# Layer-1 softmax denominators: work divided anew between VectorE and GpSimd, one pair of ones-matmuls per head pair, and later inversion and output steps

A Trainium2 kernel in raw Bass, reviewed for correctness before it was run.

## The reference

~~~python
import numpy as np
import jax
import jax.numpy as jnp
def _softmax(x, axis=-1):
    return jax.nn.softmax(x, axis=axis)
def _gelu(x):
    return jax.nn.gelu(x, approximate=True)
def _silu(x):
    return jax.nn.silu(x)
def _sigmoid(x):
    return jax.nn.sigmoid(x)
def _layernorm(x, axis=-1, eps=1e-5):
    m = jnp.mean(x, axis=axis, keepdims=True)
    v = jnp.var(x, axis=axis, keepdims=True)
    return (x - m) / jnp.sqrt(v + eps)
def _scatter_add(tgt, idx, src, axis=0):
    return tgt.at[idx].add(src)
def _segment_sum(src, seg, n):
    return jax.ops.segment_sum(src, seg, n)
kernel_name = 'mk_adj_preln_d2_adj_512_3db684'
def setup_inputs(seed: int = 0):
    np.random.seed(seed)
    _w = jnp.asarray
    def _rec_inputs():
        import jax
        import jax.numpy as jnp
        _gk = jax.random.key(seed)
        x = -0.0005207 + 1.001 * jax.random.normal(jax.random.fold_in(_gk, 1), (4096, 512), jnp.float32)
        _w = (1.0 + jnp.arange(4096, dtype=jnp.float32)) ** -0.5
        _w = _w / _w.mean()
        _pij = jnp.clip(0.00195312 * _w[:, None] * _w[None, :], 0.0, 1.0)
        _a = jax.random.uniform(jax.random.fold_in(_gk, 2), (4096, 4096)) < _pij
        _a = jnp.logical_or(_a, jnp.eye(4096, dtype=bool))
        _af = _a.astype(jnp.float32)
        adj = _af
        return x, adj
    x, adj = _rec_inputs()
    def _L0_gnn_setup():
        import jax, jax.numpy as jnp
        import numpy as np
        N = 4096
        IN = 512
        H = 8
        D = 64
        EDGE_PROB = 0.01
        key = jax.random.key(seed)
        kx, ka, kw, ko, kd = jax.random.split(key, 5)
        x = jax.random.normal(kx, (N, IN), dtype=jnp.float32)
        adj = (jax.random.uniform(ka, (N, N)) < EDGE_PROB).astype(jnp.float32)
        adj = jnp.maximum(adj, jnp.eye(N, dtype=jnp.float32))
        W = jax.random.normal(kw, (H, IN, D), dtype=jnp.float32) * (1.0 / np.sqrt(IN))
        a_origin = jax.random.normal(ko, (H, D), dtype=jnp.float32) * 0.1
        a_dst = jax.random.normal(kd, (H, D), dtype=jnp.float32) * 0.1
        return {'x': x, 'adj': adj, 'W': W, 'a_origin': a_origin, 'a_dst': a_dst}
    _L0_gnn_all = _L0_gnn_setup()
    _L0_gnn_in = {k: v for k, v in _L0_gnn_all.items() if k in ('W', 'a_origin', 'a_dst', )}
    del _L0_gnn_all
    def _L1_gnn_setup():
        import jax, jax.numpy as jnp
        import numpy as np
        N = 4096
        INPUT_DIM = 512
        KEY_DIM = 64
        OUT_DIM = 512
        N_HEADS = 8
        def _xavier_normal(key, shape, gain):
            fan_in, fan_out = (shape[-2], shape[-1])
            std = gain * (2.0 / (fan_in + fan_out)) ** 0.5
            return jax.random.normal(key, shape, dtype=jnp.float32) * std
        key = jax.random.key(seed)
        kx, ka, kk, kq, kv, ko = jax.random.split(key, 6)
        gain = 2.0 ** 0.5
        node_matrix = jax.random.normal(kx, (N, INPUT_DIM), dtype=jnp.float32)
        adjacency_matrix = jax.random.randint(ka, (N, N), 0, 2).astype(jnp.float32)
        Wks = _xavier_normal(kk, (N_HEADS, INPUT_DIM, KEY_DIM), gain)
        Wqs = _xavier_normal(kq, (N_HEADS, INPUT_DIM, KEY_DIM), gain)
        Wvs = _xavier_normal(kv, (N_HEADS, INPUT_DIM, KEY_DIM), gain)
        Wo = _xavier_normal(ko, (N_HEADS, KEY_DIM, OUT_DIM), gain)
        return {'node_matrix': node_matrix, 'adjacency_matrix': adjacency_matrix, 'Wks': Wks, 'Wqs': Wqs, 'Wvs': Wvs, 'Wo': Wo}
    _L1_gnn_all = _L1_gnn_setup()
    _L1_gnn_in = {k: v for k, v in _L1_gnn_all.items() if k in ('Wks', 'Wqs', 'Wvs', 'Wo', )}
    del _L1_gnn_all
    return {
        "x": x,
        "adj": adj,
        "L0_gnn_W": _L0_gnn_in["W"],
        "L0_gnn_a_origin": _L0_gnn_in["a_origin"],
        "L0_gnn_a_dst": _L0_gnn_in["a_dst"],
        "L1_gnn_Wks": _L1_gnn_in["Wks"],
        "L1_gnn_Wqs": _L1_gnn_in["Wqs"],
        "L1_gnn_Wvs": _L1_gnn_in["Wvs"],
        "L1_gnn_Wo": _L1_gnn_in["Wo"],
    }
def reference(x, adj, L0_gnn_W, L0_gnn_a_origin, L0_gnn_a_dst, L1_gnn_Wks, L1_gnn_Wqs, L1_gnn_Wvs, L1_gnn_Wo):
    import jax
    import jax.numpy as jnp
    def _L0_gnn_ref(x, adj, W, a_origin, a_dst):
        import jax, jax.numpy as jnp
        import numpy as np
        N = 4096
        IN = 512
        H = 8
        D = 64
        EDGE_PROB = 0.01
        mx = jnp.einsum('nf,hfd->hnd', x, W)
        s_i = jnp.einsum('hnd,hd->hn', mx, a_origin)
        t_j = jnp.einsum('hnd,hd->hn', mx, a_dst)
        logits = s_i[:, :, None] + t_j[:, None, :]
        neg_inf = jnp.finfo(logits.dtype).min
        masked = jnp.where(adj[None] > 0, logits, neg_inf)
        attn = jax.nn.softmax(masked, axis=-1)
        out_h = jnp.einsum('hij,hjd->hid', attn, mx)
        return jnp.transpose(out_h, (1, 0, 2)).reshape(N, H * D)
    def _L1_gnn_ref(node_matrix, adjacency_matrix, Wks, Wqs, Wvs, Wo):
        import jax, jax.numpy as jnp
        import numpy as np
        N = 4096
        INPUT_DIM = 512
        KEY_DIM = 64
        OUT_DIM = 512
        N_HEADS = 8
        def _xavier_normal(key, shape, gain):
            fan_in, fan_out = (shape[-2], shape[-1])
            std = gain * (2.0 / (fan_in + fan_out)) ** 0.5
            return jax.random.normal(key, shape, dtype=jnp.float32) * std
        n = adjacency_matrix.shape[0]
        adj = jnp.maximum(adjacency_matrix, jnp.eye(n, dtype=adjacency_matrix.dtype))
        keys = jnp.einsum('nj,hjk->hnk', node_matrix, Wks)
        queries = jnp.einsum('nj,hjk->hnk', node_matrix, Wqs)
        values = jnp.einsum('nj,hjk->hnk', node_matrix, Wvs)
        key_dim = Wks.shape[-1]
        atts = jnp.einsum('hqk,hmk->hqm', queries, keys) / key_dim ** 0.5
        atts = atts - 1e+16 * (1.0 - adj)[None, :, :]
        atts = jax.nn.softmax(atts, axis=-1)
        return jnp.einsum('hqm,hmk,hko->qo', atts, values, Wo)
    h = jnp.maximum(_layernorm(x, axis=-1), 0.0)
    x = x + _L0_gnn_ref(h, adj, L0_gnn_W, L0_gnn_a_origin, L0_gnn_a_dst)
    h = jnp.maximum(_layernorm(x, axis=-1), 0.0)
    x = x + _L1_gnn_ref(h, adj, L1_gnn_Wks, L1_gnn_Wqs, L1_gnn_Wvs, L1_gnn_Wo)
    return x
_drawn_inputs = setup_inputs
def setup_inputs(seed=0):
    import zlib
    import numpy as np
    out = dict(_drawn_inputs(seed))
    spreads = {}
    factors = {}
    for name, (base, spread) in spreads.items():
        noise = np.random.default_rng([zlib.crc32(name.encode()), seed]).standard_normal(out[name].shape)
        drawn = base * np.exp(spread * noise) if base else spread * noise
        out[name] = jnp.asarray(drawn.astype(out[name].dtype))
    for name, factor in factors.items():
        out[name] = (out[name] * factor).astype(out[name].dtype)
    return out
~~~

## The kernel before

This version passed the check below.

Parts that the change does not touch are left out, as marked.

~~~python
import concourse.bass as bass
from concourse import mybir
from contextlib import ExitStack
F32 = mybir.dt.float32
BF16 = mybir.dt.bfloat16
FP16 = mybir.dt.float16
FP8 = mybir.dt.float8e4
U8 = mybir.dt.uint8
ALU = mybir.AluOpType
ACT = mybir.ActivationFunctionType
AX = mybir.AxisListType
RMAX = bass.bass_isa.ReduceOp.max
P = 128
N = 4096
D = 512
H = 8
HD = D // H
NT = N // P
FC = D // P
PAIRS = H // 2
BLK = 512
NB = N // BLK
TB = BLK // P
CH = 4
KC = NT // CH
CW = N // CH
EPS = 1e-5
HEADROOM0 = 60.0
NARROW = 9.0
MX_TOP = 32768.0
E_TOP = 16384.0
HEADROOM1 = 60.0
W_TOP = 64.0
EDGE = 2.0
SB = 3
PB = 4
SG = 8
KB = 1024
def graph_layers(nc, x, adj, w0, a_dst, wk, wq, wv, wo, out):
    ctx = ExitStack()
    with ctx:
        def sb(name, shape, dt):
            return ctx.enter_context(nc.sbuf_tensor(name, shape, dt))
        def sem(name):
            return ctx.enter_context(nc.semaphore(name))
        adjt_dram = nc.dram_tensor("adjt_dram", [NT, P, N], U8, kind="Internal").ap()
        x1_dram = nc.dram_tensor("x1_dram", [N, D], F32, kind="Internal").ap()
        w_dram = nc.dram_tensor("w_dram", [3, P, 2 * FC * D], FP16, kind="Internal").ap()
        q_dram = nc.dram_tensor("q_dram", [NB, 2, H, HD, BLK], FP16, kind="Internal").ap()
        nodes = sb("nodes", [P, NT, D], F32)
        wide = sb("wide", [P, 96 * KB // 4], F32)
        work = sb("work", [P, 45568 // 4], F32)
        def part(region, at, nbytes, dt):
            return region[:, at // 4:(at + nbytes) // 4].bitcast(dt)
        hta = part(wide, 0, 4 * KB, F32).rearrange("p (b c n) -> p b c n", b=2, c=FC)
        ha = part(wide, 4 * KB, 8 * KB, F32).rearrange("p (b n) -> p b n", b=TB)
# ... lines 57 to 67 left out
        erest = part(work, 42 * KB, KB, F32).rearrange("p (t h) -> p t h", t=NT)
        adjf = part(work, 0, 16 * KB, F32).rearrange("p (c n) -> p c n", c=CH)
        adjb = part(work, 16 * KB, 8 * KB, BF16).rearrange("p (c n) -> p c n", c=CH)
        adjt = part(work, 24 * KB, 8 * KB, FP8).rearrange("p (b n) -> p b n", b=2)
        adjt_bytes = part(work, 24 * KB, 8 * KB, U8).rearrange("p (b n) -> p b n", b=2)
        xt = part(work, 32 * KB, 4 * KB, F32).rearrange("p (b n) -> p b n", b=2)
        att0 = part(work, 36 * KB, 2 * KB, F32)
        wq_sb = part(work, 0, 8 * KB, FP16).rearrange("p (s c n) -> p s c n", s=2, c=FC)
        wk_sb = part(work, 8 * KB, 8 * KB, FP16).rearrange("p (s c n) -> p s c n", s=2, c=FC)
        wv_sb = part(work, 16 * KB, 8 * KB, FP16).rearrange("p (s c n) -> p s c n", s=2, c=FC)
        wo_sb = part(work, 24 * KB, 8 * KB, F32).rearrange("p (c n) -> p c n", c=FC)
        hd = part(work, 32 * KB, 4 * KB, F32).rearrange("p (b n) -> p b n", b=2)
        keys = part(wide, 0, 64 * KB, FP16).rearrange("p (h n) -> p h n", h=H)
        htd = part(wide, 64 * KB, 16 * KB, FP16).rearrange("p (b s c n) -> p b s c n", b=2, s=2, c=FC)
        hi = part(wide, 80 * KB, 4 * KB, FP16).rearrange("p (b n) -> p b n", b=4)
        lo = part(wide, 84 * KB, 4 * KB, FP16).rearrange("p (b n) -> p b n", b=4)
        sq = part(wide, 88 * KB, 2 * KB, BF16).rearrange("p (b n) -> p b n", b=2)
        norm_max = part(wide, 90 * KB, 4 * NB * 8, F32)
        mask = part(wide, 64 * KB, 16 * KB, U8).rearrange("p (t k n) -> p t k n", t=TB, k=NT)
        qs = part(wide, 80 * KB, 16 * KB, FP16).rearrange("p (r s h n) -> p r s h n", r=PAIRS, s=2, h=2)
        prob = part(work, 0, 16 * KB, F32).rearrange("p (b h n) -> p b h n", b=4, h=2)
        psums = part(work, 16 * KB, 8 * KB, F32).rearrange("p (b h n) -> p b h n", b=2, h=2)
        xo = part(work, 40 * KB, 4 * KB, F32).rearrange("p (b n) -> p b n", b=2)
        ot = part(work, 32 * KB, 8 * KB, F32).rearrange("p (r n) -> p r n", r=PAIRS)
        identf = sb("identf", [P, P], F32)
        identb = sb("identb", [P, P], BF16)
        headones = sb("headones", [P, P], BF16)
        onesf = sb("onesf", [P, P], F32)
        stats = sb("stats", [P, TB, 6], F32)
        mv = sb("mv", [P, NT, 2], F32)
        mv1 = sb("mv1", [P, 2, 2], F32)
        mva = sb("mva", [P, TB, 2], F32)
        std = sb("std", [P, NT], F32)
        rstd = sb("rstd", [P, NT], F32)
        nmr = sb("nmr", [P, NT], F32)
        small = sb("small", [P, 48], F32)
        ext = sb("ext", [P, 2 * H + 1], F32)
# ... lines 105 to 115 left out
        bank = [ctx.enter_context(nc.psum_tensor(f"bank{i}", [P, BLK], F32)) for i in range(6, 8)]
        score = [ctx.enter_context(nc.psum_tensor(f"score{i}", [P, 2, BLK], F32)) for i in range(SB)]
        bank = [sc[:, e, :] for sc in score for e in range(2)] + [b[:, :] for b in bank]
        AHEAD = 2
# ... lines 120 to 136 left out
        xt_in = [sem(f"xt_in{u}") for u in range(2)]
        adjt_out = [sem(f"adjt_out{u}") for u in range(2)]
        c_den, c_rden, c_att, c_x1, c_stat, c_aggr = (sem(n) for n in ("c_den", "c_rden", "c_att", "c_x1", "c_stat", "c_aggr"))
        x1_out, c_mv = sem("x1_out"), sem("c_mv")
        wq_in, wk_in, wv_in, wo_in = (sem(n) for n in ("wq_in", "wk_in", "wv_in", "wo_in"))
        w_in, w_out = sem("w_in"), sem("w_out")
        w_abs, w_max, w_inv, w_scale, w_hi, w_lo = (sem(n) for n in ("w_abs", "w_max", "w_inv", "w_scale", "w_hi", "w_lo"))
        d_ht_hi, d_alpha = sem("d_ht_hi"), sem("d_alpha")
        d_h, d_tr, d_ht, d_v, d_vout = (sem(n) for n in ("d_h", "d_tr", "d_ht", "d_v", "d_vout"))
        d_qk, d_hi, d_lo, d_sq, d_nrm, d_nmax = (sem(n) for n in ("d_qk", "d_hi", "d_lo", "d_sq", "d_nrm", "d_nmax"))
        hi_out = [sem(f"hi_out{b}") for b in range(4)]
        lo_out = [sem(f"lo_out{b}") for b in range(4)]
        d_nm2, d_nm2_all, d_sprod, d_root, d_shift = (sem(n) for n in ("d_nm2", "d_nm2_all", "d_sprod", "d_root", "d_shift"))
        q_in = [sem(f"q_in{r}") for r in range(PAIRS)]
        mask_in = [sem(f"mask_in{c}") for c in range(CH)]
        s_ready, s_exp, p_masked, pv_done, sum_done, den_done = (sem(n) for n in ("s_ready", "s_exp", "p_masked", "pv_done", "sum_done", "den_done"))
        pair_added = sem("pair_added")
        o_copied, rden_done, ot_done, wo_done, out_ready = (sem(n) for n in ("o_copied", "rden_done", "ot_done", "wo_done", "out_ready"))
        xo_in = [sem(f"xo_in{b}") for b in range(2)]
        out_stored = [sem(f"out_stored{b}") for b in range(2)]
        STEPS = PAIRS * NT
        GROUPS = STEPS // SG
        SUMS = SG - 2
        after = {13: 0, 18: 1, 23: 2, 28: 3}
        ring = []
        for k in range(STEPS):
            ring.append(("scores", k))
            if k in after:
                ring.append(("output", after[k]))
        assert len(ring) % SB == 0 and len(after) == TB
        def settled(engine):
            engine.sem_inc(waits_passed, 1)
        block = ctx.enter_context(nc.Block())
        @block.sync
        def _(sp):
            for b in range(4):
                sp.sem_inc(hi_out[b], 32)
                sp.sem_inc(lo_out[b], 32)
            for g in range(NB):
# ... lines 176 to 239 left out
            def store_qk(g, idx):
                b, pair = idx % 4, idx % PAIRS
                for what, done, credit, stored, half in ((hi, d_hi, 0, hi_out, 0), (lo, d_lo, 2, lo_out, 1)):
                    sp.wait_ge(done, credit + g * 8 + idx + 1)
                    settled(sp)
                    for e in range(2):
# ... lines 246 to 259 left out
            def load_q(qb, r):
                sp.wait_ge(s_ready, STEPS * qb + NT * (r + 1))
                settled(sp)
                for half in range(2):
# ... lines 264 to 267 left out
            def load_mask(qb, c):
                sp.wait_ge(p_masked, STEPS * qb + STEPS - NT + KC * (c + 1))
                settled(sp)
                sp.dma_start(mask[:, :, c * KC:(c + 1) * KC, :].rearrange("p t k n -> p t (k n)"),
# ... lines 272 to 308 left out
        def _(pool):
            nc.gpsimd.memset(identf[:, :], 0.0).then_inc(zeroed, 1)
            nc.gpsimd.memset(identb[:, :], 0.0).then_inc(zeroed, 1)
            nc.gpsimd.memset(onesf[:, :], 1.0).then_inc(consts_ready, 1)
            nc.gpsimd.memset(eps_c, EPS).then_inc(consts_ready, 1)
            nc.gpsimd.memset(esplit[:, :, 2, :], 0.0).then_inc(e_zero, 1)
            pool.wait_ge(zeroed, 2)
            for m in (identf, identb):
                nc.gpsimd.affine_select(out=m[:, :], in_=m[:, :], compare_op=ALU.not_equal, fill=1.0, base=0,
                                        pattern=[[-1, P]], channel_multiplier=1).then_inc(consts_ready, 1)
            pool.wait_ge(w_abs, 1)
            nc.gpsimd.partition_all_reduce(wmax_all, wmax, P, RMAX).then_inc(w_max, 1)
            pool.wait_ge(w_scale, 1)
            for m in range(3):
                nc.gpsimd.tensor_scalar(wf[:, m, :], wf[:, m, :], wscale[:, m:m + 1], None, ALU.mult).then_inc(w_abs, 1)
                pool.wait_ge(w_abs, m + 2)
                nc.gpsimd.tensor_copy(wsplit[:, m, 0, :], wf[:, m, :]).then_inc(w_hi, 1)
                pool.wait_ge(w_hi, m + 1)
                nc.gpsimd.tensor_tensor(wsplit[:, m, 1, :], wf[:, m, :], wsplit[:, m, 0, :], ALU.subtract).then_inc(w_lo, 1)
            pool.wait_ge(ext_done, 3)
            nc.gpsimd.partition_all_reduce(ext_all[:, :], ext[:, :], P, RMAX).then_inc(ext_all_done, 1)
            pool.sem_inc(d_sq, 4)
            with pool.Fori(0, NB) as g:
                for idx in range(8):
                    pool.wait_ge(d_hi, g * 8 + idx + 1)
                    pool.wait_ge(d_nrm, g * 8 + idx + 1)
                    nc.gpsimd.tensor_tensor(sq[:, idx % 2, :], hi[:, idx % 4, :], hi[:, idx % 4, :], ALU.mult).then_inc(d_sq, 1)
            pool.wait_ge(d_nm2, 2)
            nc.gpsimd.partition_all_reduce(nm2_all, nm2, P, RMAX).then_inc(d_nm2_all, 1)
            pool.sem_inc(sum_done, SUMS)
            with pool.Fori(0, NB) as qb:
                for k in range(STEPS):
                    b, g = k % SG, k // SG
                    if b < 2:
                        continue
                    pool.wait_ge(p_masked, STEPS * (qb + 1) + k + 1)
                    if b == 2:
                        pool.wait_ge(pair_added, GROUPS * qb + g + 1)
                    else:
                        pool.wait_ge(sum_done, SUMS * (GROUPS * qb + g + 1) + b - 2)
                    nc.gpsimd.tensor_tensor(psums[:, g % 2, :, :], psums[:, g % 2, :, :], prob[:, k % PB, :, :],
                                            ALU.add).then_inc(sum_done, 1)
        @block.scalar
        def _(act):
            act.wait_ge(consts_ready, 8)
            act.sem_inc(a_mx, 2)
            def std_a(g):
                act.wait_ge(aggr_done, TB * (g + 1))
                settled(act)
                nc.scalar.activation(std[:, bass.ds(g * TB, TB)], mv[:, bass.ds(g * TB, TB), 1], ACT.Sqrt, bias=eps_c).then_inc(std_done, 1)
            def norm_a(g, j):
                t = g * TB + j
                if j == 0:
                    act.wait_ge(nmr_done, g + 1)
                act.wait_ge(a_tr, t + 1)
                nc.scalar.activation(ha[:, j, :], nodes[:, bass.ds(t, 1), :].rearrange("p o d -> p (o d)"), ACT.Relu,
                                     bias=nmr[:, bass.ds(t, 1)], scale=rstd[:, bass.ds(t, 1)]).then_inc(a_h, 1)
            def block_a(g, more_stats, more):
                if more_stats:
                    std_a(g + AHEAD)
                for j in range(TB):
# ... lines 370 to 373 left out
                    settled(act)
                    nc.scalar.copy(nodes[:, bass.ds(t, 1), :].rearrange("p o d -> p (o d)"), bank[2 + j % 2]).then_inc(a_mx, 1)
            for g in range(AHEAD):
                std_a(g)
# ... lines 378 to 431 left out
            for j in range(TB):
                norm_tile(j, j)
            def project(g, last):
                for j in range(TB):
                    t = g * TB + j
# ... lines 437 to 442 left out
                for idx in range(8):
                    act.wait_ge(d_qk, 2 + g * 8 + idx + 1)
                    act.wait_ge(hi_out[idx % 4], 32 * (2 * g + idx // 4 + 1))
                    act.wait_ge(d_sq, g * 8 + idx + 1)
                    nc.scalar.copy(hi[:, idx % 4, :], bank[4 + idx % 2]).then_inc(d_hi, 1)
            with act.Fori(0, NB - 1) as g:
                project(g, False)
# ... lines 450 to 454 left out
            def copy_attention(qb, r):
                if r == 0:
                    act.wait_ge(wo_done, TB * qb)
                act.wait_ge(pv_done, PB + STEPS * qb + (r + 1) * NT)
                nc.scalar.copy(ot[:, r, :], bank[6]).then_inc(o_copied, 1)
            def exps(qb, first):
                for at, (kind, k) in enumerate(ring):
                    if kind == "output":
                        continue
                    act.wait_ge(s_ready, STEPS * (qb + 1) + k + 1)
                    sc = score[at % SB][:, :, :]
                    nc.scalar.activation(sc, sc, ACT.Exp, bias=neg_shift, scale=alpha).then_inc(s_exp, 1)
                    if k % NT == 1 and k > NT:
                        if k // NT == 1 and first:
                            act.wait_ge(pv_done, PB + NT)
                            nc.scalar.copy(ot[:, 0, :], bank[6]).then_inc(o_copied, 1)
                        else:
                            copy_attention(qb, k // NT - 1)
# ... lines 473 to 479 left out
        def _(dve):
            for e in range(2):
                for f in range(2):
                    nc.vector.memset(headones[e * HD:(e + 1) * HD, f * HD:(f + 1) * HD], float(e == f)).then_inc(consts_ready, 1)
            dve.sem_inc(a_ht, 2)
            dve.sem_inc(c_cast, CH)
# ... lines 486 to 507 left out
            def copy_ha(t, j):
                dve.wait_ge(a_tr, TB + t + 1)
                dve.wait_ge(a_mm, t + 1)
                nc.vector.tensor_copy(hta[:, j % 2, :, :], bank[j % 2].rearrange("p (c n) -> p c n", c=FC)).then_inc(a_ht, 1)
            def logits_a(t, j):
                dve.wait_ge(a_mx, 2 + t + 1)
                nc.vector.tensor_tensor(prod[:, j % 2, :], nodes[:, bass.ds(t, 1), :].rearrange("p o d -> p (o d)"),
                                        adst, ALU.mult).then_inc(a_prod, 1)
                nc.vector.tensor_reduce(mabs[:, bass.ds(t, 1)], nodes[:, bass.ds(t, 1), :].rearrange("p o d -> p (o d)"),
                                        AX.X, ALU.max, apply_absolute_value=True).then_inc(a_mabs, 1)
                dve.wait_ge(a_prod, t + 1)
                nc.vector.tensor_reduce(tall[:, bass.ds(t, 1), :].rearrange("p o h -> p (o h)"),
                                        prod[:, j % 2, :].rearrange("p (h d) -> p h d", h=H), AX.X, ALU.add).then_inc(a_t, 1)
            def block_a(g, more_stats, more):
                if more_stats:
# ... lines 523 to 546 left out
            dve.wait_ge(w_in, 16 * 3 * FC)
            nc.vector.tensor_reduce(wmax, wf, AX.X, ALU.max, apply_absolute_value=True).then_inc(w_abs, 1)
            with dve.Fori(2, 3) as g:
                block_a(g, True, True)
            dve.wait_ge(w_max, 1)
            nc.vector.tensor_scalar(wmax_all, wmax_all, 1e-12, None, ALU.max).then_inc(w_inv, 1)
            dve.wait_ge(w_inv, 1)
            nc.vector.reciprocal(wscale, wmax_all).then_inc(w_inv, 1)
# ... lines 555 to 570 left out
            t_by_head = tall.rearrange("p t h -> p h t")
            nc.vector.tensor_reduce(ext[:, 0:H], t_by_head, AX.X, ALU.max).then_inc(ext_done, 1)
            nc.vector.tensor_reduce(ext[:, H:2 * H], t_by_head, AX.X, ALU.min, negate=True).then_inc(ext_done, 1)
            nc.vector.tensor_reduce(ext[:, 2 * H:2 * H + 1], mabs[:, :], AX.X, ALU.max).then_inc(ext_done, 1)
            dve.wait_ge(ext_all_done, 1)
            nc.vector.tensor_tensor(tall, tall, ext_all[:, 0:H].rearrange("p (o h) -> p o h", o=1).broadcast_to([P, NT, H]),
                                    ALU.subtract).then_inc(b_seq, 1)
            nc.vector.tensor_tensor(range8, ext_all[:, 0:H], ext_all[:, H:2 * H], ALU.add).then_inc(b_seq, 1)
            dve.wait_ge(b_seq, 2)
            nc.vector.tensor_reduce(t_range, range8, AX.X, ALU.max).then_inc(b_seq, 1)
            dve.wait_ge(b_seq, 3)
            nc.vector.tensor_scalar(room_c, t_range, NARROW, HEADROOM0, ALU.is_gt, ALU.mult).then_inc(tsub_done, 1)
            nc.vector.tensor_scalar(wide_range[:, :], t_range, NARROW, None, ALU.is_gt).then_inc(b_flag, 1)
            nc.vector.tensor_scalar(mx_over, ext_all[:, 2 * H:2 * H + 1], 1e-24, 1.0 / MX_TOP, ALU.max, ALU.mult).then_inc(b_seq, 1)
            dve.wait_ge(b_seq, 4)
            nc.vector.reciprocal(mx_scale, mx_over).then_inc(b_seq, 1)
# ... lines 587 to 590 left out
            def weigh(g):
                v = nodes[:, g * TB:(g + 1) * TB, :].rearrange("p t (h d) -> p (t h) d", h=H)
                e = expt[:, g * TB:(g + 1) * TB, :].rearrange("p t (h o) -> p (t h) o", o=1).broadcast_to([P, TB * H, HD])
                nc.vector.scalar_tensor_tensor(out=v, in0=v, scalar=mx_scale, in1=e, op0=ALU.mult, op1=ALU.mult).then_inc(b_val, 1)
            def rest(g, high, out, done):
                nc.vector.tensor_tensor(out, nodes[:, g * TB:(g + 1) * TB, :], high[:, g * TB:(g + 1) * TB, 0, :],
                                        ALU.subtract).then_inc(done, 1)
            dve.wait_ge(b_seq, 6)
            dve.wait_ge(w_out, 16 * 3)
# ... lines 600 to 628 left out
            def finish_tile(t, u, i):
                dve.wait_ge(c_mm, 2 + t + 1)
                nc.vector.tensor_reduce(den8, bank[2 + u][:, 0:3 * H].rearrange("p (s h) -> p h s", s=3), AX.X, ALU.add).then_inc(c_den, 1)
                dve.wait_ge(c_den, t + 1)
                nc.vector.reciprocal(rden8, den8).then_inc(c_rden, 1)
# ... lines 634 to 641 left out
                row = nodes[:, bass.ds(t, 1), :].rearrange("p o d -> p (o d)")
                nc.vector.tensor_tensor(row, att0, xt[:, u, :], ALU.add).then_inc(c_x1, 1)
                dve.wait_ge(c_x1, 2 + t + 1)
                settled(dve)
# ... lines 646 to 671 left out
            def norms(g, idx):
                kind = 1 if idx < PAIRS else 0
                dve.wait_ge(d_nrm, 2 + g * 8 + idx + 1)
                nc.vector.tensor_reduce(norm_max[:, bass.ds(g * 8 + kind * PAIRS + idx % PAIRS, 1)],
                                        bank[6 + idx % 2], AX.X, ALU.max).then_inc(d_nmax, 1)
            def project(g, u, last):
                if not last:
                    for j in range(TB):
                        copy_ht(g + 1, j, 1 - u)
                for idx in range(8):
                    dve.wait_ge(d_hi, g * 8 + idx + 1)
                    dve.wait_ge(lo_out[idx % 4], 32 * (2 * g + idx // 4 + 1))
                    nc.vector.tensor_tensor(lo[:, idx % 4, :], bank[4 + idx % 2], hi[:, idx % 4, :], ALU.subtract).then_inc(d_lo, 1)
                    if idx >= 2:
                        norms(g, idx - 2)
# ... lines 687 to 691 left out
            project(NB - 2, 0, False)
            project(NB - 1, 1, True)
            dve.wait_ge(d_nmax, 2 + 8 * NB)
            for kind in range(2):
                nc.vector.tensor_reduce(nm2[:, kind:kind + 1],
                                        norm_max.rearrange("p (g k r) -> p k g r", g=NB, k=2)[:, kind, :, :],
                                        AX.XY, ALU.max).then_inc(d_nm2, 1)
            dve.wait_ge(d_nm2_all, 1)
            nc.vector.tensor_tensor(s_prod, nm2_all[:, 0:1], nm2_all[:, 1:2], ALU.mult).then_inc(d_sprod, 1)
            nc.vector.scalar_tensor_tensor(out=alpha, in0=wmax_all[:, 0:1], scalar=1.0 / (HD ** 0.5 * W_TOP * W_TOP),
                                           in1=wmax_all[:, 1:2], op0=ALU.mult, op1=ALU.mult).then_inc(d_alpha, 1)
            dve.wait_ge(d_alpha, 1)
            dve.wait_ge(d_root, 1)
            nc.vector.scalar_tensor_tensor(out=neg_shift, in0=s_root, scalar=-1.0, in1=alpha, op0=ALU.mult, op1=ALU.mult).then_inc(d_alpha, 1)
            dve.wait_ge(d_alpha, 2)
            nc.vector.tensor_scalar(neg_shift, neg_shift, HEADROOM1, 0.0, ALU.add, ALU.min).then_inc(d_shift, 1)
            dve.sem_inc(p_masked, STEPS)
            dve.sem_inc(ot_done, 1)
            def invert(qb, r, j):
                if j == 0:
                    dve.wait_ge(den_done, 2 + GROUPS * qb + (r + 1) * NT // SG)
                part_of = bank[7][:, j * P:(j + 1) * P]
                nc.vector.reciprocal(part_of, part_of).then_inc(rden_done, 1)
            def divide(qb, r):
                dve.wait_ge(rden_done, TB * (PAIRS * qb + r + 1))
                dve.wait_ge(o_copied, 1 + PAIRS * qb + r + 1)
                nc.vector.tensor_tensor(ot[:, r, :], ot[:, r, :], bank[7], ALU.mult).then_inc(ot_done, 1)
            def add_x1(qb, r, src):
                dve.wait_ge(wo_done, TB * qb + r + 1)
                dve.wait_ge(xo_in[r % 2], 16 * (2 * qb + r // 2 + 1))
                nc.vector.tensor_tensor(xo[:, r % 2, :], xo[:, r % 2, :], src, ALU.add).then_inc(out_ready, 1)
            def masks(qb, first):
                for at, (kind, k) in enumerate(ring):
                    if kind == "output":
                        if not first:
                            add_x1(qb - 1, k, score[at % SB][:, 0, :])
                        continue
                    r, kt = k // NT, k % NT
                    if r == 0 and kt % KC == 0:
                        dve.wait_ge(mask_in[kt // KC], 16 * (qb + 1))
                    dve.wait_ge(s_exp, STEPS * qb + k + 1)
                    dve.wait_ge(pv_done, STEPS * qb + k + 1)
                    g, b = (k - PB) // SG, (k - PB) % SG
                    if b < 2:
                        dve.wait_ge(pair_added, GROUPS * qb + g + 1)
                    else:
                        dve.wait_ge(sum_done, SUMS * (GROUPS * qb + g + 1) + b - 1)
                    nc.vector.tensor_tensor(prob[:, k % PB, :, :].rearrange("p h (t n) -> p h t n", t=TB),
                                            score[at % SB][:, :, :].rearrange("p h (t n) -> p h t n", t=TB),
                                            mask[:, :, kt, :].unsqueeze(1).broadcast_to([P, 2, TB, P]), ALU.mult).then_inc(p_masked, 1)
                    if k % SG == 1:
                        g = k // SG
                        dve.wait_ge(p_masked, STEPS * (qb + 1) + k + 1)
                        dve.wait_ge(den_done, GROUPS * qb + g + 1)
                        nc.vector.tensor_tensor(psums[:, g % 2, :, :], prob[:, (k - 1) % PB, :, :], prob[:, k % PB, :, :],
                                                ALU.add).then_inc(pair_added, 1)
                    if (r or not first) and kt in (4, 5, 6, 7, 8):
                        done = (qb, r - 1) if r else (qb - 1, PAIRS - 1)
                        if kt < 8:
                            invert(*done, kt - 4)
                        else:
                            divide(*done)
            masks(0, True)
            with dve.Fori(1, NB) as qb:
                masks(qb, False)
            for j in range(TB):
                invert(NB - 1, PAIRS - 1, j)
            divide(NB - 1, PAIRS - 1)
            for r in range(TB):
                add_x1(NB - 1, r, score[r % SB][:, 0, :])
        @block.tensor
        def _(pe):
            pe.wait_ge(consts_ready, 8)
            pe.sem_inc(a_tr, TB)
            pe.sem_inc(a_mm, 2)
            pe.sem_inc(c_tr, CH)
            pe.sem_inc(c_mm, 2)
            pe.sem_inc(d_tr, 2)
            pe.sem_inc(d_v, 2)
            pe.sem_inc(d_qk, 2)
            pe.sem_inc(d_nrm, 2)
            def transpose_a(t, j):
                pe.wait_ge(a_h, t + 1)
                pe.wait_ge(a_ht, t + 1)
                for c in range(FC):
                    last = nc.tensor.transpose(bank[j % 2][:, c * P:(c + 1) * P], ha[:, j % TB, c * P:(c + 1) * P], identf[:, :])
                last.then_inc(a_tr, 1)
            def block_a(g, more):
                for j in range(TB):
# ... lines 781 to 785 left out
                    for c in range(FC):
                        last = nc.tensor.matmul(bank[2 + j % 2], hta[:, j % 2, c, :], w0_sb[:, c, :], start=c == 0, stop=c == FC - 1)
                    last.then_inc(a_mm, 1)
            transpose_a(0, 0)
            transpose_a(1, 1)
# ... lines 791 to 794 left out
            def transpose_adj(n, c):
                pe.wait_ge(c_cast, CH + CH * n + c + 1)
                pe.wait_ge(c_adjt, CH * n + c + 1)
                for k in range(KC):
                    last = nc.tensor.transpose(bank[4 + c].bitcast(BF16)[:, k * P:(k + 1) * P], adjb[:, c, k * P:(k + 1) * P], identb[:, :])
                last.then_inc(c_tr, 1)
            for c in range(CH):
                transpose_adj(0, c)
            pe.wait_ge(e_low, 1)
            pe.wait_ge(e_zero, 1)
            def attend(t, u, last_tile, emx_parts, e_parts, parts):
                pe.wait_ge(c_acc, t + 1)
                for c in range(CH):
# ... lines 808 to 817 left out
                    if c == CH - 1:
                        last.then_inc(c_mm, 1)
                    if not last_tile:
                        transpose_adj(t + 1, c)
# ... lines 822 to 833 left out
            def transpose_d(g, j):
# ... lines 835 to 837 left out
                for c in range(FC):
                    last = nc.tensor.transpose(bank[j % 2][:, c * P:(c + 1) * P], hd[:, j % 2, c * P:(c + 1) * P], identf[:, :])
                last.then_inc(d_tr, 1)
            PRODUCTS = [(a, b, c) for c in range(FC) for a, b in ((0, 0), (0, 1), (1, 0))]
            def project(g, u, last_block):
                pe.wait_ge(d_ht, 2 + TB * (g + 1))
                for j in range(TB):
                    t = g * TB + j
                    pe.wait_ge(d_vout, t + 1)
                    for n, (hs, ws, c) in enumerate(PRODUCTS):
                        last = nc.tensor.matmul(bank[2 + j % 2], htd[:, u, hs, c, j * P:(j + 1) * P], wv_sb[:, ws, c, :],
                                                start=n == 0, stop=n == len(PRODUCTS) - 1)
                    last.then_inc(d_v, 1)
                    if not last_block:
                        transpose_d(g + 1, j)
                def norm(idx):
                    pe.wait_ge(d_sq, 4 + g * 8 + idx + 1)
                    pe.wait_ge(d_nmax, g * 8 + idx + 1)
                    nc.tensor.matmul(bank[6 + idx % 2], headones[:, :], sq[:, idx % 2, :], start=True, stop=True).then_inc(d_nrm, 1)
                for idx in range(8):
                    w = wk_sb if idx < PAIRS else wq_sb
                    pair = idx % PAIRS
                    pe.wait_ge(d_lo, g * 8 + idx + 1)
                    for n, (ws, hs, c) in enumerate(PRODUCTS):
                        last = nc.tensor.matmul(bank[4 + idx % 2], w[:, ws, c, pair * P:(pair + 1) * P], htd[:, u, hs, c, :],
                                                start=n == 0, stop=n == len(PRODUCTS) - 1)
                    last.then_inc(d_qk, 1)
                    if idx >= 2:
                        norm(idx - 2)
                norm(6)
                norm(7)
            for j in range(TB):
                transpose_d(0, j)
            for s in (wv_in, wk_in, wq_in):
                pe.wait_ge(s, 16)
            with pe.Fori(0, NB // 2 - 1) as i:
                project(2 * i, 0, False)
                project(2 * i + 1, 1, False)
            project(NB - 2, 0, False)
            project(NB - 1, 1, True)
            pe.sem_inc(s_ready, STEPS)
            pe.sem_inc(pv_done, PB)
            pe.sem_inc(den_done, 2)
            pe.wait_ge(d_vout, 2 + NT)
            pe.wait_ge(d_shift, 1)
            pe.wait_ge(wo_in, 16 * FC)
            def scores(qb, k, buf):
                r, kt = k // NT, k % NT
                if kt == 0:
                    pe.wait_ge(q_in[r], 64 * (qb + 1))
                for e in range(2):
                    for s in range(2):
                        last = nc.tensor.matmul(score[buf][:, e, :], keys[:, 2 * r + e, kt * P:(kt + 1) * P],
                                                qs[:, r, s, e, :], start=s == 0, stop=s == 1)
                last.then_inc(s_ready, 1)
            def output(qb, r, buf):
                pe.wait_ge(ot_done, 1 + PAIRS * (qb + 1))
                for c in range(PAIRS):
                    last = nc.tensor.matmul(score[buf][:, 0, :], ot[:, c, r * P:(r + 1) * P], wo_sb[:, c, :],
                                            start=c == 0, stop=c == PAIRS - 1)
                last.then_inc(wo_done, 1)
            def values(qb, k):
                r, kt = k // NT, k % NT
                if kt == 0:
                    pe.wait_ge(o_copied, PAIRS * qb + r + 1)
                pe.wait_ge(p_masked, STEPS * (qb + 1) + k + 1)
                for e in range(2):
                    last = nc.tensor.matmul(bank[6][e * HD:(e + 1) * HD, :],
                                            nodes[:, kt, (2 * r + e) * HD:(2 * r + e + 1) * HD],
                                            prob[:, k % PB, e, :], start=kt == 0, stop=kt == NT - 1)
                last.then_inc(pv_done, 1)
            def denominators(qb, g):
                r, first, last_group = g // (NT // SG), g % (NT // SG) == 0, (g + 1) % (NT // SG) == 0
                if first:
                    pe.wait_ge(ot_done, PAIRS * qb + r + 1)
                pe.wait_ge(sum_done, SUMS * (GROUPS * qb + g + 2))
                for e in range(2):
                    last = nc.tensor.matmul(bank[7][e * HD:(e + 1) * HD, :], onesf[:, 0:HD], psums[:, g % 2, e, :],
                                            start=first, stop=last_group)
                last.then_inc(den_done, 1)
            def attention(qb, first):
                for at in range(len(ring)):
                    before, k = ring[at - SB]
                    if at < SB:
                        if not first:
                            values(qb - 1, k)
                    elif before == "scores":
                        values(qb, k)
                        if k % SG == 2 and k > SG:
                            denominators(qb, k // SG - 1)
                        elif k == 2 and not first:
                            denominators(qb - 1, GROUPS - 1)
                    elif not first:
                        pe.wait_ge(out_ready, TB * (qb - 1) + k + 1)
                    kind, k = ring[at]
                    if kind == "scores":
                        scores(qb, k, at % SB)
                    elif not first:
                        output(qb - 1, k, at % SB)
            attention(0, True)
            with pe.Fori(1, NB) as qb:
                attention(qb, False)
            for at in range(-SB, 0):
                values(NB - 1, ring[at][1])
            denominators(NB - 1, GROUPS - 1)
            for r in range(TB):
                if r >= SB:
                    pe.wait_ge(out_ready, TB * (NB - 1) + r - SB + 1)
                output(NB - 1, r, r % SB)
_INS = ["x", "adj", "L0_gnn_W", "L0_gnn_a_dst", "L1_gnn_Wks", "L1_gnn_Wqs", "L1_gnn_Wvs", "L1_gnn_Wo"]
def kernel(x, adj, L0_gnn_W, L0_gnn_a_origin, L0_gnn_a_dst, L1_gnn_Wks, L1_gnn_Wqs, L1_gnn_Wvs, L1_gnn_Wo):
    import numpy as _np
    import concourse.bacc as _bacc
    from concourse import mybir as _mybir
    from concourse.bass_utils import run_bass_kernel_spmd as _run
    given = dict(zip(_INS, (x, adj, L0_gnn_W, L0_gnn_a_dst, L1_gnn_Wks, L1_gnn_Wqs, L1_gnn_Wvs, L1_gnn_Wo)))
    nc = _bacc.Bacc("TRN2", target_bir_lowering=False, num_devices=1)
    arrays, args = {}, []
    for name in _INS:
        a = _np.ascontiguousarray(given[name])
        arrays[f"in_{name}_dram"] = a
        args.append(nc.dram_tensor(f"in_{name}_dram", a.shape, _mybir.dt.from_np(a.dtype), kind="ExternalInput").ap())
    out = nc.dram_tensor("out_0_dram", (N, D), F32, kind="ExternalOutput").ap()
# ... lines 961 to 964 left out
~~~

## The change

The change replaces the eight-step partial sums of masked probabilities by two running sums per head pair. GpSimd adds the 24 key tiles in `SHARED` into `pool_sum`, and VectorE adds the 8 tiles in `OWN` into `own_sum`. VectorE joins the two early in the next pair, so TensorE needs one pair of ones-matmuls per head pair where it had four. The inversion, division and output steps move later to leave time for the join.

~~~diff
--- before.py
+++ after.py
@@ -33,9 +33,10 @@
 W_TOP = 64.0
 EDGE = 2.0
 SB = 3
 PB = 4
-SG = 8
+OWN = (6, 7, 11, 15, 19, 23, 27, 31)
+SHARED = [k for k in range(N // P) if k not in OWN]
 KB = 1024
 def graph_layers(nc, x, adj, w0, a_dst, wk, wq, wv, wo, out):
     ctx = ExitStack()
     with ctx:
@@ -85,9 +86,10 @@
         norm_max = part(wide, 90 * KB, 4 * NB * 8, F32)
         mask = part(wide, 64 * KB, 16 * KB, U8).rearrange("p (t k n) -> p t k n", t=TB, k=NT)
         qs = part(wide, 80 * KB, 16 * KB, FP16).rearrange("p (r s h n) -> p r s h n", r=PAIRS, s=2, h=2)
         prob = part(work, 0, 16 * KB, F32).rearrange("p (b h n) -> p b h n", b=4, h=2)
-        psums = part(work, 16 * KB, 8 * KB, F32).rearrange("p (b h n) -> p b h n", b=2, h=2)
+        pool_sum = part(work, 16 * KB, 4 * KB, F32).rearrange("p (h n) -> p h n", h=2)
+        own_sum = part(work, 20 * KB, 4 * KB, F32).rearrange("p (h n) -> p h n", h=2)
         xo = part(work, 40 * KB, 4 * KB, F32).rearrange("p (b n) -> p b n", b=2)
         ot = part(work, 32 * KB, 8 * KB, F32).rearrange("p (r n) -> p r n", r=PAIRS)
         identf = sb("identf", [P, P], F32)
         identb = sb("identb", [P, P], BF16)
@@ -148,17 +150,19 @@
         lo_out = [sem(f"lo_out{b}") for b in range(4)]
         d_nm2, d_nm2_all, d_sprod, d_root, d_shift = (sem(n) for n in ("d_nm2", "d_nm2_all", "d_sprod", "d_root", "d_shift"))
         q_in = [sem(f"q_in{r}") for r in range(PAIRS)]
         mask_in = [sem(f"mask_in{c}") for c in range(CH)]
-        s_ready, s_exp, p_masked, pv_done, sum_done, den_done = (sem(n) for n in ("s_ready", "s_exp", "p_masked", "pv_done", "sum_done", "den_done"))
-        pair_added = sem("pair_added")
+        s_ready, s_exp, p_masked, pv_done, den_done = (sem(n) for n in ("s_ready", "s_exp", "p_masked", "pv_done", "den_done"))
+        pool_added, own_added, sums_joined = sem("pool_added"), sem("own_added"), sem("sums_joined")
         o_copied, rden_done, ot_done, wo_done, out_ready = (sem(n) for n in ("o_copied", "rden_done", "ot_done", "wo_done", "out_ready"))
         xo_in = [sem(f"xo_in{b}") for b in range(2)]
         out_stored = [sem(f"out_stored{b}") for b in range(2)]
         STEPS = PAIRS * NT
-        GROUPS = STEPS // SG
-        SUMS = SG - 2
-        after = {13: 0, 18: 1, 23: 2, 28: 3}
+        POOL_ADDS, OWN_ADDS = len(SHARED) - 1, len(OWN) - 1
+        def added(kt):
+            return max((OWN if kt in OWN else SHARED).index(kt), 1)
+        JOIN, SUM_UP, INVERT = 1, 4, 8
+        after = {17: 0, 21: 1, 25: 2, 29: 3}
         ring = []
         for k in range(STEPS):
             ring.append(("scores", k))
             if k in after:
@@ -334,21 +338,22 @@
                     pool.wait_ge(d_nrm, g * 8 + idx + 1)
                     nc.gpsimd.tensor_tensor(sq[:, idx % 2, :], hi[:, idx % 4, :], hi[:, idx % 4, :], ALU.mult).then_inc(d_sq, 1)
             pool.wait_ge(d_nm2, 2)
             nc.gpsimd.partition_all_reduce(nm2_all, nm2, P, RMAX).then_inc(d_nm2_all, 1)
-            pool.sem_inc(sum_done, SUMS)
+            pool.sem_inc(pool_added, POOL_ADDS)
             with pool.Fori(0, NB) as qb:
-                for k in range(STEPS):
-                    b, g = k % SG, k // SG
-                    if b < 2:
-                        continue
-                    pool.wait_ge(p_masked, STEPS * (qb + 1) + k + 1)
-                    if b == 2:
-                        pool.wait_ge(pair_added, GROUPS * qb + g + 1)
-                    else:
-                        pool.wait_ge(sum_done, SUMS * (GROUPS * qb + g + 1) + b - 2)
-                    nc.gpsimd.tensor_tensor(psums[:, g % 2, :, :], psums[:, g % 2, :, :], prob[:, k % PB, :, :],
-                                            ALU.add).then_inc(sum_done, 1)
+                for r in range(PAIRS):
+                    pair = PAIRS * qb + r
+                    for n in range(1, len(SHARED)):
+                        k = r * NT + SHARED[n]
+                        pool.wait_ge(p_masked, STEPS * (qb + 1) + k + 1)
+                        if n == 1:
+                            pool.wait_ge(sums_joined, pair + 1)
+                            nc.gpsimd.tensor_tensor(pool_sum, prob[:, (r * NT + SHARED[0]) % PB, :, :], prob[:, k % PB, :, :],
+                                                    ALU.add).then_inc(pool_added, 1)
+                        else:
+                            pool.wait_ge(pool_added, POOL_ADDS * (pair + 1) + n - 1)
+                            nc.gpsimd.tensor_tensor(pool_sum, pool_sum, prob[:, k % PB, :, :], ALU.add).then_inc(pool_added, 1)
         @block.scalar
         def _(act):
             act.wait_ge(consts_ready, 8)
             act.sem_inc(a_mx, 2)
@@ -706,11 +711,29 @@
             dve.wait_ge(d_alpha, 2)
             nc.vector.tensor_scalar(neg_shift, neg_shift, HEADROOM1, 0.0, ALU.add, ALU.min).then_inc(d_shift, 1)
             dve.sem_inc(p_masked, STEPS)
             dve.sem_inc(ot_done, 1)
+            dve.sem_inc(own_added, OWN_ADDS)
+            dve.sem_inc(sums_joined, 1)
+            def add_own(qb, r, kt):
+                n, k, pair = OWN.index(kt), r * NT + kt, PAIRS * qb + r
+                if n == 0:
+                    return
+                dve.wait_ge(p_masked, STEPS * (qb + 1) + k + 1)
+                if n == 1:
+                    dve.wait_ge(den_done, pair + 1)
+                    nc.vector.tensor_tensor(own_sum, prob[:, (r * NT + OWN[0]) % PB, :, :], prob[:, k % PB, :, :],
+                                            ALU.add).then_inc(own_added, 1)
+                else:
+                    dve.wait_ge(own_added, OWN_ADDS * (pair + 1) + n - 1)
+                    nc.vector.tensor_tensor(own_sum, own_sum, prob[:, k % PB, :, :], ALU.add).then_inc(own_added, 1)
+            def join(qb, r):
+                dve.wait_ge(own_added, OWN_ADDS * (PAIRS * qb + r + 2))
+                dve.wait_ge(pool_added, POOL_ADDS * (PAIRS * qb + r + 2))
+                nc.vector.tensor_tensor(own_sum, own_sum, pool_sum, ALU.add).then_inc(sums_joined, 1)
             def invert(qb, r, j):
                 if j == 0:
-                    dve.wait_ge(den_done, 2 + GROUPS * qb + (r + 1) * NT // SG)
+                    dve.wait_ge(den_done, 1 + PAIRS * qb + r + 1)
                 part_of = bank[7][:, j * P:(j + 1) * P]
                 nc.vector.reciprocal(part_of, part_of).then_inc(rden_done, 1)
             def divide(qb, r):
                 dve.wait_ge(rden_done, TB * (PAIRS * qb + r + 1))
@@ -730,31 +753,30 @@
                     if r == 0 and kt % KC == 0:
                         dve.wait_ge(mask_in[kt // KC], 16 * (qb + 1))
                     dve.wait_ge(s_exp, STEPS * qb + k + 1)
                     dve.wait_ge(pv_done, STEPS * qb + k + 1)
-                    g, b = (k - PB) // SG, (k - PB) % SG
-                    if b < 2:
-                        dve.wait_ge(pair_added, GROUPS * qb + g + 1)
+                    before, used = (k - PB) // NT, (k - PB) % NT
+                    if used in OWN:
+                        dve.wait_ge(own_added, OWN_ADDS * (PAIRS * qb + before + 1) + added(used))
                     else:
-                        dve.wait_ge(sum_done, SUMS * (GROUPS * qb + g + 1) + b - 1)
+                        dve.wait_ge(pool_added, POOL_ADDS * (PAIRS * qb + before + 1) + added(used))
                     nc.vector.tensor_tensor(prob[:, k % PB, :, :].rearrange("p h (t n) -> p h t n", t=TB),
                                             score[at % SB][:, :, :].rearrange("p h (t n) -> p h t n", t=TB),
                                             mask[:, :, kt, :].unsqueeze(1).broadcast_to([P, 2, TB, P]), ALU.mult).then_inc(p_masked, 1)
-                    if k % SG == 1:
-                        g = k // SG
-                        dve.wait_ge(p_masked, STEPS * (qb + 1) + k + 1)
-                        dve.wait_ge(den_done, GROUPS * qb + g + 1)
-                        nc.vector.tensor_tensor(psums[:, g % 2, :, :], prob[:, (k - 1) % PB, :, :], prob[:, k % PB, :, :],
-                                                ALU.add).then_inc(pair_added, 1)
-                    if (r or not first) and kt in (4, 5, 6, 7, 8):
+                    if kt in OWN:
+                        add_own(qb, r, kt)
+                    if r or not first:
                         done = (qb, r - 1) if r else (qb - 1, PAIRS - 1)
-                        if kt < 8:
-                            invert(*done, kt - 4)
-                        else:
+                        if kt == JOIN:
+                            join(*done)
+                        if INVERT <= kt < INVERT + TB:
+                            invert(*done, kt - INVERT)
+                        if kt == INVERT + TB:
                             divide(*done)
             masks(0, True)
             with dve.Fori(1, NB) as qb:
                 masks(qb, False)
+            join(NB - 1, PAIRS - 1)
             for j in range(TB):
                 invert(NB - 1, PAIRS - 1, j)
             divide(NB - 1, PAIRS - 1)
             for r in range(TB):
@@ -876,9 +898,9 @@
             project(NB - 2, 0, False)
             project(NB - 1, 1, True)
             pe.sem_inc(s_ready, STEPS)
             pe.sem_inc(pv_done, PB)
-            pe.sem_inc(den_done, 2)
+            pe.sem_inc(den_done, 1)
             pe.wait_ge(d_vout, 2 + NT)
             pe.wait_ge(d_shift, 1)
             pe.wait_ge(wo_in, 16 * FC)
             def scores(qb, k, buf):
@@ -905,16 +927,13 @@
                     last = nc.tensor.matmul(bank[6][e * HD:(e + 1) * HD, :],
                                             nodes[:, kt, (2 * r + e) * HD:(2 * r + e + 1) * HD],
                                             prob[:, k % PB, e, :], start=kt == 0, stop=kt == NT - 1)
                 last.then_inc(pv_done, 1)
-            def denominators(qb, g):
-                r, first, last_group = g // (NT // SG), g % (NT // SG) == 0, (g + 1) % (NT // SG) == 0
-                if first:
-                    pe.wait_ge(ot_done, PAIRS * qb + r + 1)
-                pe.wait_ge(sum_done, SUMS * (GROUPS * qb + g + 2))
+            def denominators(qb, r):
+                pe.wait_ge(ot_done, PAIRS * qb + r + 1)
+                pe.wait_ge(sums_joined, 1 + PAIRS * qb + r + 1)
                 for e in range(2):
-                    last = nc.tensor.matmul(bank[7][e * HD:(e + 1) * HD, :], onesf[:, 0:HD], psums[:, g % 2, e, :],
-                                            start=first, stop=last_group)
+                    last = nc.tensor.matmul(bank[7][e * HD:(e + 1) * HD, :], onesf[:, 0:HD], own_sum[:, e, :], start=True, stop=True)
                 last.then_inc(den_done, 1)
             def attention(qb, first):
                 for at in range(len(ring)):
                     before, k = ring[at - SB]
@@ -922,12 +941,12 @@
                         if not first:
                             values(qb - 1, k)
                     elif before == "scores":
                         values(qb, k)
-                        if k % SG == 2 and k > SG:
-                            denominators(qb, k // SG - 1)
-                        elif k == 2 and not first:
-                            denominators(qb - 1, GROUPS - 1)
+                        if k % NT == SUM_UP and k > NT:
+                            denominators(qb, k // NT - 1)
+                        elif k == SUM_UP and not first:
+                            denominators(qb - 1, PAIRS - 1)
                     elif not first:
                         pe.wait_ge(out_ready, TB * (qb - 1) + k + 1)
                     kind, k = ring[at]
                     if kind == "scores":
@@ -938,9 +957,9 @@
             with pe.Fori(1, NB) as qb:
                 attention(qb, False)
             for at in range(-SB, 0):
                 values(NB - 1, ring[at][1])
-            denominators(NB - 1, GROUPS - 1)
+            denominators(NB - 1, PAIRS - 1)
             for r in range(TB):
                 if r >= SB:
                     pe.wait_ge(out_ready, TB * (NB - 1) + r - SB + 1)
                 output(NB - 1, r, r % SB)
~~~

## The check

The check is the build for the chip, then a run in the instruction-level simulator with its race detector on. The run must end, and the outputs must be finite and agree with the reference within bounds. The ways it can end:

A. it passes
B. a data race: two accesses to the same memory (SBUF, PSUM or DRAM) that nothing orders, a PSUM bank conflict among them
C. a semaphore race: a wait that different increments can meet, or an increment or clear that is not ordered with a wait and can change what the wait sees
D. deadlock or hang: instructions wait on each other for ever, whether the build finds the cycle, the simulator stops, or the run times out
E. NaN or inf turns up in an output or on the way
F. wrong values: finite, but they differ from the reference by more than the check allows
G. a read of memory that was never written or still holds another tile's data, or an access out of bounds
H. the build refuses the kernel: no space, an operand or instruction that the hardware rules do not allow, or a check of the builder such as low-precision accumulation
I. the chip stops the program with an error

## The review, before the run

Constants: `STEPS` = 128, `POOL_ADDS` = 23, `OWN_ADDS` = 7. `OWN` and `SHARED` split 0..31 exactly, so each key tile is added once.

**Reuse of `prob` slots (most intricate).** Step k overwrites the slot of step k-4.
- TensorE's read is closed by `pv_done >= STEPS*qb + k + 1`, with a credit of `PB`.
- The adder's read is closed by `own_added` or `pool_added`, chosen by `used`.
- `added()` gives 1 for the first two entries of a list, because one add consumes both. Tile 0 is read by the add at kt=1 and its slot is rewritten at kt=4. Tile 6 is read at kt=7 and rewritten at kt=10.
- For k<4, `before` = -1 and `used` is 28..31. In the first block the needs are pool 21, 22, 23 and own 7, which the initial credits of 23 and 7 meet.

**Counts.** Let p be the global pair index.
- After add n of pair p, `pool_added` is 23(p+1)+n. The pool's own waits ask for n-1, so each add is ordered after the previous one. The Trainium skill's GPSIMD Engine Reference requires this wait, since consecutive Pool instructions are no barrier between cores.
- `join` asks for 7(p+2) and 23(p+2), which is all adds of pair p.
- `sums_joined` is p+2 after `join(p)`. `denominators` waits for p+2, and the pool's first add of pair p waits for p+1.
- `den_done` is p+2 after pair p, and `invert` waits for p+2. The first own add of pair p waits for p+1, so TensorE has finished reading `own_sum` of pair p-1.
- After the loop, pair 31 needs `ot_done` 32 (1+31 divides) and `sums_joined` 33. The trailing `join(NB - 1, PAIRS - 1)` supplies the latter.

**Deadlock.**
- At kt=1 VectorE masks first, then joins. The join needs the pool adds up to kt=30 and VectorE's own adds up to kt=31 of the previous pair, whose tiles are already masked.
- The pool's first add needs that join and mask 1. Mask 4 needs that add. There is no cycle.
- `denominators` for the previous pair follows `values` at kt=4 and precedes the scores of kt=7. VectorE's `den_done` waits at kt=7 and kt=8 therefore come after it in the dependency order.
- The divide at kt=12 precedes the first output after k=17. The last output, after k=29, precedes the ACT copy at k=33 that waits on `wo_done`.

**Output positions.** They become ring entries 18, 23, 28 and 33, in buffers 0, 2, 1 and 0. TensorE, ScalarE and VectorE all use `at % SB`. Reuse after an output waits on `out_ready`, and reuse after scores waits on `p_masked` through `values`. The ring is 132 long and still divisible by 3.

**`own_sum` and `pool_sum` memory.** They split the old 8 KB of `psums`, which overlaps `wv_sb`. The first pool write waits on `p_masked` for step 1. That follows `s_exp`, then `s_ready`, then score matmuls issued after every projection matmul. Both sums start with a two-operand write, so no stale or unwritten bytes are read.

**Same-engine hazards on VectorE.** `add_own` waits on `p_masked` before reading `prob`, and on `own_added` before reading the running sum. `join` waits on `own_added`.

**Bank 7.** Both matmuls use `start=True, stop=True` on partitions 0–63 and 64–127. The PSUM page of the Trainium skill puts the clear at bank × quadrant, so neither disturbs the other. The next write waits on `ot_done`, after the divide has read the bank.

**Semaphore races.** Each new counter is monotonic and incremented by a single engine.

**Operands and numerics.** Adds are fp32 [128, 2, 512] in SBUF, and GpSimd touches no PSUM. The sum is reassociated in fp32 only.

Least trust: the moved output steps against the omitted SP loop that loads `xo` and stores results. The outputs stay in r=0, before the s_ready count of 32 that `load_q` waits for, so the relative order of those events appears unchanged.

Chances: A 90%, B 3%, C 1%, D 3%, E 0.5%, F 1%, G 0.5%, H 0.7%, I 0.3%.

Forecast: A.

## The result

The version passed the check.

## Why

Every new reuse is covered by a counter whose value has been worked out, and every waiter stands after its supplier in the dependency order. Below, p is the global pair index. The broken variants are reasoned from the code and not run.

**Slots of `prob`.** Step k rewrites the slot of step k-4. `dve.wait_ge(pv_done, STEPS * qb + k + 1)` closes TensorE's read, and the wait chosen by `if used in OWN:` closes the adder's read. `added()` returns at least 1 because the first add consumes two tiles.

The start of `OWN` is tight. Tiles 6 and 7 use slots 2 and 3, and the add after mask 7 reads both; slot 2 is rewritten at tile 10. Had `OWN` begun with 3 and 7, both tiles would sit in slot 3. VectorE's wait before mask 7 would then ask for an add that stands after that same mask in its own stream, so it would hang.

**The join.** On VectorE, `join(*done)` stands after mask 1 and before mask 4. Mask 4 waits for GpSimd's first add of pair p. That add waits for `sums_joined` to reach p+1, which `join` of pair p-1 supplies. With `JOIN = 4`, the join would stand behind mask 4 on the same engine. Mask 4 would wait for GpSimd, GpSimd would wait for the join, and from pair 1 on nothing could move.

**`pool_sum` and `own_sum`.** GpSimd's first write waits `sums_joined, pair + 1`, so the join has read the previous `pool_sum`. VectorE's first write waits `den_done, pair + 1`, so TensorE has read the previous `own_sum`. The second wait states its order directly. TensorE also issues the scores of tile 7 after those matmuls, and mask 7 depends on those scores; whether the detector would accept the wait's absence was not run.

**The denominators.** TensorE issues them after the values of tile 4 and before the scores of tile 7. VectorE's first own add waits for `den_done` after mask 7. With `SUM_UP = 8`, TensorE would first run the values of tile 8, which wait for mask 8. That mask stands after the own add on VectorE, so the two engines would wait on each other.

**Credits.** `den_done` now rises once per pair from a credit of 1. After pair p it is p+2, which `invert` asks for as `1 + PAIRS * qb + r + 1`. Keeping the old credit of 2 would let the waits of `invert` and of the first own add pass one pair early. In the tail, where no later score stands between, `invert` of pair 31 could then run before its denominators, a race. The first four masks need 21, 22 and 23 pool adds and 7 own adds, which the credits of 23 and 7 meet exactly.

**Tail.** Pair 31 needs `sums_joined` at 33. The loop reaches 32, and `join(NB - 1, PAIRS - 1)` gives the last one. Without it TensorE would never issue the final denominators.

**Output steps.** They land at ring places 18, 23, 28 and 33. All engines index `score` by `at % SB`, and the ring is still 132 long. The divide at tile 12 precedes the first output.

The pass shows that the code shown and the lines left out, the SP loop included, agree on this input. It does not show which waits are redundant, nor whether the change saves time.

## On a chip

The simulator pass leaves open the speed on a chip. The SBUF page of the Trainium skill says that a VectorE instruction with two SBUF inputs contends with a GpSimd instruction that reads SBUF, and one fully blocks. `add_own` issues such instructions, and they can run beside the GpSimd adds (the join cannot: it waits for the last add of one pair, and the first add of the next waits for it). The gain is therefore not shown; no chip run appears above.

## The review in hindsight

The forecast of A was right. The deciding step was to write each counter as a function of the pair index (`pool_added` as 23(p+1)+n, `sums_joined` and `den_done` as p+2) and then to follow join, first pool add and mask 4 in code order. That closed both the races and the possible cycle. The trailing join was checked with its own number, 33, which is where a loop conversion of this kind is easily left one short.

One argument was too strong. The review said that the GpSimd self-wait is required because "consecutive Pool instructions are no barrier between cores". The rule it leans on concerns partitions written by a different core. Here each add reads and writes `pool_sum` on the same 128 partitions, so each core rereads only its own. The wait is a safe ordering, but that rule does not demand it; whether the detector would accept its absence was not run.

The review showed that the slots of tiles 6 and 7 are safe, but it did not say why `OWN` cannot begin 3, 7. Tile 6 has the narrowest margin in `OWN`: three tiles from its add to the rewrite of its slot, against four for the other entries.

The place named as least trusted, the left-out SP loop, could not be settled by reading; the run settled it for this input.

## What to carry to other kernels

When a reduction over rotating slots is regrouped, write each semaphore as a function of the global group index, credits included, and check the first four slots, one middle group and the tail. When one add consumes two slots, check that their distance is smaller than the number of slots and that the add stands before the first rewrite. When a join or a matmul moves along a pipeline, list per engine what stands before it and after it, and look for a wait that its own engine must satisfy later.
